# A change to a kernel

A Trainium2 kernel in Tile. Each change is traced through the code before it is run; then its result is given, and at the end why.

## The inputs

From the reference program:

~~~python
kernel_name = 'mk_gnn_preln_d1_gnn_r8_0cdbfd'
_drawn_inputs = setup_inputs
def setup_inputs(seed: int=0):
    np.random.seed(seed)
    _w = jnp.asarray
    def _rec_inputs():
        import jax
        import jax.numpy as jnp
        _gk = jax.random.key(seed)
        x = -0.0008691 + 1 * jax.random.normal(jax.random.fold_in(_gk, 1), (6250, 128), jnp.float32)
        _s = jax.random.randint(jax.random.fold_in(_gk, 2), (100000,), 0, 6250, jnp.int32)
        _d = jax.random.randint(jax.random.fold_in(_gk, 3), (100000,), 0, 6250, jnp.int32)
        _loop = jnp.arange(6250, dtype=jnp.int32)
        src = jnp.concatenate([_s, _d, _loop])
        dst = jnp.concatenate([_d, _s, _loop])
        _o = jnp.argsort(dst, stable=True)
        src = src[_o]
        dst = dst[_o]
        return (x, src, dst)
    x, src, dst = _rec_inputs()
    def _L0_gnn_setup():
        import jax, jax.numpy as jnp
        import numpy as np
        N_NODES = 1250
        N_EDGES = 80000
        IN_CH = 128
        OUT_CH = 128
        key = jax.random.key(seed)
        k1, k2, k3, k4 = jax.random.split(key, 4)
        x = jax.random.normal(k1, (N_NODES, IN_CH), dtype=jnp.float32)
        edge_index = jax.random.randint(k2, (2, N_EDGES), 0, N_NODES, dtype=jnp.int64)
        bound = 1.0 / np.sqrt(2 * IN_CH)
        W = jax.random.uniform(k3, (OUT_CH, 2 * IN_CH), dtype=jnp.float32, minval=-bound, maxval=bound)
        b = jax.random.uniform(k4, (OUT_CH,), dtype=jnp.float32, minval=-bound, maxval=bound)
        return {'x': x, 'W': W, 'b': b, 'edge_index': edge_index}
    _L0_gnn_all = _L0_gnn_setup()
    _L0_gnn_in = {k: v for k, v in _L0_gnn_all.items() if k in ('W', 'b')}
    del _L0_gnn_all
    return {'x': x, 'src': src, 'dst': dst, 'L0_gnn_W': _L0_gnn_in['W'], 'L0_gnn_b': _L0_gnn_in['b']}
def setup_inputs(seed=0):
    import zlib
    import numpy as np
    out = dict(_drawn_inputs(seed))
    spreads = {}
    factors = {}
    for name, (base, spread) in spreads.items():
        noise = np.random.default_rng([zlib.crc32(name.encode()), seed]).standard_normal(out[name].shape)
        drawn = base * np.exp(spread * noise) if base else spread * noise
        out[name] = jnp.asarray(drawn.astype(out[name].dtype))
    for name, factor in factors.items():
        out[name] = (out[name] * factor).astype(out[name].dtype)
    return out
~~~

## The kernel

This version passes the check below. Parts that the changes do not touch are left out, as marked.

~~~python
import math
from contextlib import ExitStack
import concourse.bass as bass
import concourse.tile as tile
from concourse import mybir
from concourse.masks import make_identity
F32 = mybir.dt.float32
F32R = mybir.dt.float32r
F16 = mybir.dt.float16
BF16 = mybir.dt.bfloat16
I32 = mybir.dt.int32
I16 = mybir.dt.int16
AF = mybir.ActivationFunctionType
ALU = mybir.AluOpType
PSUM = bass.MemoryType.PSUM
DRAM = bass.MemoryType.DRAM
P = 128
FMAX = float.fromhex("0x1.fffffep+127")
FMAXR = float.fromhex("0x1.ffep+127")
VMAX = 1.0e30
WMAX = 1.0e30
EPS = 1e-5
MAGIC = 12582912.0
L = 125
LD = 49
WIN = 1792
NBLK = WIN // P
HWIN = 1024
SH = 41
# ... lines 30 to 36 stand in the diff
LEAD = 20
AHEAD = 36
# ... lines 39 to 45 stand in the diff
DB = PB + 13
H = NBLK // 2
def divisor_near(n, target, most):
    return min((d for d in range(1, most + 1) if n % d == 0), key=lambda d: abs(d - target))
def gnn_kernel(tc, x, src, dst, W, b, out):
    nc = tc.nc
    N, C = x.shape
    E = src.shape[0]
    Q = N // L
    assert C == P and Q * L == N and Q <= 50 and P * LD >= N and E >= 2 * HWIN and N < 1 << DB - PB
    KROW = 50
    GQ = 10
    NG = GR // U
    assert GR % U == 0 and GR + OV <= ST and NS <= ST and 2 * WIN <= 1 << PB
    STEP = round(E * LD / N)
    LASTD = N - (P - 1) * LD
    PARTS = ((0, 112), (112, L))
    deg = E / N
    near = [min(max(round((P * i + P / 2) / deg - WN / 2), 0), LD - WN) for i in range(NBLK)]
    DPARTS = ((0, 4, 126), (4, 8, 162), (8, 12, 196), (12, 16, 234), (16, 20, 268), (20, 24, 298), (24, 28, 320), (28, 32, 350),
              (32, LD, GR + 1))
    LATED = DPARTS[-1][0]
    SG = Q - MG
    V = nc.vector
    G_ = nc.gpsimd
    A_ = nc.scalar
    T_ = nc.tensor
    S_ = nc.sync
    NPAD = P * LD
    LN_ = P // TL * TL
    NT_LAST = P - LN_
    NL = N - LN_ * LD
    RB = 2 * LD
    def at(ap, offset, pattern):
        return bass.AP(tensor=ap.tensor, offset=ap.offset + offset, ap=pattern)
    def gather(o, table, idx, behind=None):
        i = G_.indirect_dma_start(out=o, out_offset=None, in_=table,
                                  in_offset=bass.IndirectOffsetOnAxis(ap=idx, axis=0))
        if behind is not None:
            tc.add_manual_dep(i.ins, behind.ins.name,
                              mybir.DependencyInfo(mybir.DependencyClass.Sync, mybir.DependencyReason.DATA))
    def iota(o, pattern, base, mult):
        G_.iota(o, pattern=pattern, base=base, channel_multiplier=mult, allow_small_or_imprecise_dtypes=True)
    with ExitStack() as ctx:
        const = ctx.enter_context(tc.tile_pool(name="const", bufs=1))
        dram = ctx.enter_context(tc.tile_pool(name="dram", bufs=1, space=DRAM))
        Bt = dram.tile([NPAD, C], F32, name="Bt")
        LE = dram.tile([NT_LAST * LD, 1], I32, name="LE")
        SC = dram.tile([2, 1], I32, name="SC")
        LT = dram.tile([P * ST, 1], I32, name="LT")
        M = dram.tile([P * (GR + 2), C], F32, name="M")
        M_v = M.rearrange("(k p) c -> p k c", p=P)
        bad = const.tile([1, 1], I32, name="bad")
        ident = const.tile([P, P], F32, name="ident")
        wT = const.tile([P, 2 * C], F32, name="wT")
        bb = const.tile([L, C], F32, name="bb")
        eps = const.tile([L, 1], F32, name="eps")
        with ExitStack() as body:
            body.enter_context(tc.manual_schedule())
            keep = body.enter_context(tc.tile_pool(name="keep", bufs=1))
            identb = keep.tile([P, P], BF16, name="identb")
            Bp = keep.tile([L + 1, 2, Q, C], F32R, name="Bp")
            Sel = keep.tile([P, Q, L + 1], F16, name="Sel")
            acc = keep.tile([P, Q * (L + 1)], F32, name="acc")
            X = keep.tile([P, Q * C], F32, name="X")
            IQ = keep.tile([P, Q], BF16, name="IQ")
            IW = keep.tile([P, WN, 2], BF16, name="IW")
            IL = keep.tile([P, NBLK, LD], BF16, name="IL")
            nlo = keep.tile([P, NBLK], F32, name="nlo")
            T3 = keep.tile([P, 4, WIN], BF16, name="T3")
            TD, TV = (T3[:, i].rearrange("p (r t) -> p r t", t=2) for i in range(2))
            TQ = T3[:, 2:].rearrange("p i r -> p (i r)").rearrange("p (r t) -> p r t", t=2)
            Vb = [keep.tile([P, 512], F16, name=f"Vb{i}") for i in range(2)]
            Vf = [keep.tile([P, 512], F16, name=f"Vf{i}") for i in range(2)]
            zero = keep.tile([P, 2 * C], BF16, name="zero")
            ridx = keep.tile([P, GR], I32, name="ridx")
            slim = keep.tile([P, GR], F32, name="slim")
            lane_dl = keep.tile([P, NS], I32, name="lane_dl")
            badc = keep.tile([P, 32], F32, name="badc")
            ones = keep.tile([P, P], F32, name="ones")
# ... lines 126 to 151 left out
            def gather_row(behind=None):
                k = state["gathered"]
                if k < GR:
# ... lines 155 to 177 left out
            for u_ in (1, 0):
                homes[u_] = []
                for w_ in (SQ, WN):
                    n_ = units[u_][1] * w_ * NBLK
                    h_ = early_b[:, at_:at_ + n_]
                    homes[u_].append(h_.rearrange("p (r w) -> p r w", w=w_) if w_ == SQ else
# ... lines 184 to 187 left out
            def pieces(u_):
                l0, nl = units[u_]
                OHQ, OHD = homes[u_]
# ... lines 191 to 214 left out
            def mats(u_, a, z):
                l0, nl = units[u_]
                t, off = divmod(l0, TL)
                n = cols[t]
                if off == 0 and a == 0:
                    if t > 0:
                        pvs[t] = loop["ps_v"].tile([P, 512], F32, name="pv")
                OHQ, OHD = homes[u_]
                pv = pvs[t][:, :n].rearrange("q (l d) -> q l d", d=LD)
                for j in range(a, min(z, nl // 2 * NBLK)):
                    l, i = j // NBLK * 2, j % NBLK
                    r = (l // 2 * NBLK + i) * 2
                    w = OHQ[:, r:r + 2].rearrange("p s q -> p (s q)")
                    r = (l // 2 * H + i // 2) * 2
                    m = OHD[:, r:r + 2, :, i % 2]
                    if l0 + l + 2 < P:
                        todo = ((pv[:, off + l:off + l + 2, near[i]:near[i] + WN], m),)
                    else:
                        todo = ((pv[:, off + l, near[i]:near[i] + WN], m[:, 0]),
                                (pv[:, off + l + 1], loop["OHL"][:, i]))
                    for o, m in todo:
                        T_.matmul(o, w, m, start=off + j == 0, stop=True, skip_group_check=True)
            def square(t):
# ... lines 238 to 241 left out
                for j in range(2):
                    src_ = pv[SQ * j:SQ * j + Q, :, j]
                    k0, k1 = SQ * j, SQ * j + Q
                    ops.append((v[:Q, :, j], src_, AF.Identity, shift_u[k0:k1]))
                    ops.append((v[SQ:SQ + Q, :, j], src_, AF.Square, shift_f[k0:k1]))
                ops.append((Vf[t % 2][:Q, :n], Vb[t % 2][:Q, :n], AF.Identity, shift_v[:Q, 1:]))
                ops.append((Vf[t % 2][SQ:SQ + Q, :n], Vb[t % 2][:Q, :n], AF.Square, shift_v[:Q, :1]))
# ... lines 249 to 254 left out
            with ExitStack() as pre:
# ... lines 256 to 316 left out
                for a, z, o in ((0, MG, -SG), (MG, SG, MG), (SG, Q, 0)):
# ... lines 318 to 421 left out
                for r in range(2):
                    S_.dma_start(Bp[L:L + 1, r, :SG].bitcast(F32), at(frow, r * C, [list(frow.ap[0]), [0, SG], [1, C]]))
                    S_.dma_start(Bp[L:L + 1, r, SG:].bitcast(F32), at(frow, C, [list(frow.ap[0]), [0, MG], [1, C]]))
                S_.dma_start(M_v[:, 0], none)
                for j, w_ in enumerate((swin, dwin)):
# ... lines 427 to 463 left out
                def apart():
                    V.tensor_copy(bs[:, :P], spread.pop("p")[:1, :P])
# ... lines 466 to 475 left out
                NP_ = Q // 2
                steps = [dict() for _ in range(NP_)]
# ... lines 478 to 512 left out
                def remainder(k):
                    pm = steps[k].pop("pm")
# ... lines 515 to 524 left out
                for k in range(NP_ + 2):
                    for f, n in ((turn, k), (product, k - 1), (first_b, k - 1), (remainder, k - 2), (staged, k - 1)):
                        if 0 <= n < NP_:
                            micro.append((n if f is turn else -1, lambda f=f, n=n: f(n),
                                          {turn: 0.25, product: 1.02, remainder: 0.13}.get(f, 0.0)))
                def ln(n):
                    for _ in range(min(n, len(micro))):
# ... lines 532 to 534 left out
                        micro.pop(0)[1]()
# ... lines 536 to 570 left out
                def count(w, e=None, first=False, last=False):
# ... lines 572 to 578 left out
                    queue.append(mm)
                    return e
                def flush(keep_):
                    while len(queue) > keep_:
                        queue.pop(0)()
# ... lines 584 to 606 left out
                V.tensor_scalar(count(negb, first=True), qn, 2.0 * MG, None, op0=ALU.is_lt)
# ... lines 608 to 624 left out
                for g, i in ((1, -1), (2, 4), (3, 9), (4, 14)):
                    q0, qh, q1 = g * GQ, g * GQ + GQ // 2, g * GQ + GQ
                    if g > 1:
                        among[i].append(lambda a=q0, z=qh: moments(a, z))
                    among[i + 1].append(lambda a=qh, z=q1: moments(a, z))
                    among[i + 2].append(lambda g=g, a=q0, z=q1: later.__setitem__(g, scales(a, z)))
                    among[i + 4].append(lambda g=g: settled(g))
# ... lines 632 to 640 left out
                for j in range(Q // GQ):
# ... lines 642 to 644 left out
                    among[(0, 1, 4, 8, 12)[j]].append(put_x)
                for i in range(10):
                    among[24 + i].append(lambda i=i: sels(i))
                for i, lag in enumerate(lags):
# ... lines 649 to 691 left out
                def spread_a():
                    p = spread.pop("n")
                    V.tensor_scalar_add(rows[:, 0, :P], p[:1, :P], -float(GR))
# ... lines 695 to 698 left out
                    V.scalar_tensor_tensor(rows[:, 3, :P], lrow, float(GR - OV - ST), rows[:, 3, :P], op0=ALU.add, op1=ALU.add)
                    V.tensor_scalar_max(rows[:, 3, :P], rows[:, 3, :P], 0.0)
                    V.tensor_scalar(badc[:1, 3:4], rows[:, 1, P + 1:P + 2], 0.0, None, op0=ALU.is_gt)
                def spread_c():
                    p = spread["c"] = ps_m.tile([P, 512], F32, name="pm")
                    for j, (r, o) in enumerate(((3, 0), (1, 1), (1, 2))):
                        T_.matmul(p[:, j:j + 1], rows[:, r, o:o + P], ones[:1, :1], start=True, stop=True)
                def spread_b():
                    p = spread.pop("c")
                    V.tensor_copy(cols_, p[:, :1])
                    V.tensor_copy(over_, p[:, 1:2])
                    V.tensor_scalar(lim, over_, -1.0, float(GR), op0=ALU.mult, op1=ALU.add)
# ... lines 711 to 723 left out
                def turned(t, h, *todo):
                    pt = dup.rearrange("p (j l) -> p j l", l=P)
                    a, z = ((0, 8), (8, NBLK))[h]
                    for j in range(a, z):
                        if t is TD:
                            T_.matmul(pt[:, j], one_b[:1], near_b[:1, j:j + 1].to_broadcast([1, P]), start=True, stop=False)
                        for m, (e, w) in enumerate(todo):
# ... lines 731 to 755 left out
                def build(u_):
                    for f in pieces(u_):
                        paced(f())
                    mats(u_, 0, UL * NBLK)
# ... lines 760 to 764 left out
                def clear(o):
                    A_.copy(o[:, :, Q:], zero[:, :SQ - Q].rearrange("p (o n) -> p o n", o=1).to_broadcast([P, o.shape[1], SQ - Q]))
                def clear_early(u_):
                    clear(homes[u_][0])
# ... lines 769 to 773 left out
                rest = {i: [] for i in range(12)}
                both = [(t, h, todo) for t, todo in ((TD, ((dlc, identb),)), (TV, ((vm, identb), (low, negL))),
                                                     (TQ, ((dups, sgI), (name, halfI)))) for h in (0, 1)]
                turns = [lambda t=t, h=h, todo=todo: turned(t, h, *todo) for t, h, todo in both]
                rest[0] += [spread_0, spread_a, lambda: rest_of(3, lambda: kept(1024), lambda: kept(1536), turns[0]), spread_c]
                rest[1] += [spread_b, lambda: rest_of(3, *turns[1:4]), lambda: rest_of(-(-len(micro) // 5), *turns[4:])]
                rest[5] += [load_first]
                rest[6] += [lambda: clear_early(0), lambda: own_last(0), lambda: own_last(1), lambda: own_last(2),
                            lambda: own_last(3), lambda: clear_early(1)]
                rest[7] += [begin_rows, lambda: build(0), lambda: A_.activation(scrap, less, AF.Copy, accum_out=badc[:, 0:1])]
                rest[8] += [lambda: build(1), first_own] + [lambda j=j: feats(0, j) for j in range(6)]
                for i in range(11):
                    step = pass_(i)
                    if i > 7:
                        paced(step)
                    for f in rest[i]:
                        f()
                tail_ = mask[:, :NS]
                V.tensor_scalar(tail_, kk, nres, float(63 << DB), op0=ALU.is_gt, op1=ALU.mult)
                V.tensor_tensor(pk[:, :NS], pk[:, :NS], tail_, ALU.bitwise_or)
                S_.dma_start(LT.rearrange("(p s) o -> p (s o)", p=P), pk[:, :ST])
                assert state["gathered"] < LEAD
                while state["gathered"] < LEAD:
                    gather_row()
                first, part, moved, sd = (X.bitcast(I32)[:, GB * U * C + j * OV:GB * U * C + (j + 1) * OV + (j == 3)]
                                          for j in range(4))
                V.tensor_copy(part, pk[:, GR - OV:GR])
                V.tensor_scalar(ridx[:, R0:GR - OV], pk[:, R0:GR - OV], PB, (1 << DB - PB) - 1, op0=ALU.logical_shift_right,
                                op1=ALU.bitwise_and)
                V.tensor_scalar(lane_dl, pk[:, :NS], DB, None, op0=ALU.logical_shift_right)
                gather(first, LT[:, :], cols_[:, 0:1])
                V.tensor_scalar(moved, kk[:, :OV], ovm, None, op0=ALU.is_gt)
                def limits(s, dl):
                    n_ = s.shape[-1]
                    V.tensor_tensor(s, dl[:, 1:n_ + 1], dl[:, :n_], ALU.is_equal)
                    V.tensor_scalar(s, s, -0.5, FMAX, op0=ALU.add, op1=ALU.mult)
                limits(slim[:, 1:GR - OV], lane_dl)
                V.tensor_copy(sd[:, :1], lane_dl[:, GR - OV - 1:GR - OV])
                dl_b = dlc.rearrange("p (b s) -> p b s", s=P)
                V.tensor_copy(edge[:, 0], dl_b[:, :, 0])
                V.tensor_scalar(edge[:, 1], dl_b[:, :, P - 1], float(LD), 1.0 - WN, op0=ALU.min, op1=ALU.add)
                S_.dma_start(bb, at(b, 0, [[0, L], [1, C]]))
            with ExitStack() as main:
                Rp = main.enter_context(tc.tile_pool(name="Rp", bufs=1))
                R = Rp.tile([P, LD, C], F32, name="R")
                mid = ExitStack()
                hot = mid.enter_context(tc.tile_pool(name="hot", bufs=1))
                ohp = mid.enter_context(tc.tile_pool(name="ohp", bufs=6))
                two = mid.enter_context(tc.tile_pool(name="two", bufs=2))
                ps_z = mid.enter_context(tc.tile_pool(name="ps_z", bufs=3, space=PSUM))
                ps_s = mid.enter_context(tc.tile_pool(name="ps_s", bufs=2, space=PSUM))
                ps_v = mid.enter_context(tc.tile_pool(name="ps_v", bufs=1, space=PSUM))
                OHQs = [hot.tile([P, m * NBLK, SQ], BF16, name=f"OHQ{m}") for m in (UL, TL - UL)]
                OHDs = [hot.tile([P, m * H, WN, 2], BF16, name=f"OHD{m}") for m in (UL, TL - UL)]
                loop["OHL"] = hot.tile([P, NBLK, LD], BF16, name="OHL")
                loop["ps_v"] = ps_v
                for u_ in range(2, len(units)):
                    homes[u_] = (OHQs[u_ % 2], OHDs[u_ % 2])
                own_b = {}
                def load_own(t):
                    c0 = tiles[t][0] * LD
                    nb = cols[t] // 98
                    own_b[t] = two.tile([98, 5, C], F32, name="ownb", bufs=1)
                    S_.dma_start(own_b[t][:, :nb], Bt[c0:c0 + cols[t]].rearrange("(k r) c -> r k c", r=98))
                def put_own(t):
                    c0 = tiles[t][0] * LD
                    z = ps_z.tile([P, 512], F32, name="z")
                    for k in range(cols[t] // 98):
                        T_.transpose(z[:, k * 98:k * 98 + 98], own_b[t][:, k], ident[:98, :98])
                    A_.copy(acc[:, c0:c0 + cols[t]], z[:, :cols[t]])
                spare_x = X[:, GB * U * C + 4 * OV + 2:]
                plan = {}
                between = []
                fill = {"most": 6}
                tm = {"pe": 0.0, "dve": 0.0, "act": 0.0, "pool": 0.0}
                land = [0.0] * LEAD
                def spend(e, t, after=0.0):
                    tm[e] = max(tm[e], after) + t
                    return tm[e]
                def at_pair(p, i, f, pe=0.0, act=0.0, dve=0.0):
# ... lines 854 to 861 stand in the diff
                    if p % 2 == 0:
                        for u_, i, due_ in ((p + 3, 0, 9), (p + 4, 10, 23)):
                            if u_ < len(units):
                                costs = (0.62, 0.62, 0.59, 0.59, 0.68, 0.68) if units[u_][1] == UL else (0.43, 0.43, 0.41, 0.41, 0.48, 0.48)
                                at_pair(p, i, lambda u_=u_, costs=costs: (between.extend(zip(pieces(u_), costs)), fill.update(most=6)))
                                for j in range(due_ - 5, due_ + 1):
                                    at_pair(p, j, lambda n=due_ - j: fill.update(most=n))
                for t in range(NT - 1):
                    at_pair(2 * t, 1, lambda t=t: load_own(t + 1))
                    at_pair(2 * t + 1, 4, lambda t=t: put_own(t + 1), pe=0.42, act=0.57)
                def moments_known():
                    for v, op, o in ((VMAX, ALU.is_lt, badc[:L, 16:17]), (-VMAX, ALU.is_gt, badc[:L, 17:18])):
                        V.tensor_scalar(fl[:L, :Q], mv[:, :, 1], v, None, op0=op, op1=ALU.add, accum_out=o)
                        V.tensor_scalar(o, o, -1.0, float(Q), op0=ALU.mult, op1=ALU.add)
                def lists_known():
                    V.tensor_scalar(badc[:, 2:3], nres, float(NS), None, op0=ALU.is_gt)
                    V.tensor_scalar(badc[:, 4:5], over_, float(OV), None, op0=ALU.is_gt)
                    V.tensor_tensor(own_n[:, :2], own_n[:, :2], own_n[:, 2:], ALU.add)
                    V.tensor_tensor(own_n[:, :1], own_n[:, :1], own_n[:, 1:2], ALU.add)
                    V.tensor_tensor(badc[:, 6:7], own_n[:, :1], cnt_x, ALU.not_equal)
                def edges_known():
                    V.tensor_tensor(fl[:, :NBLK], edge[:, 0], nlo, ALU.is_lt)
                    V.tensor_tensor(fl[:, NBLK:2 * NBLK], edge[:, 1], nlo, ALU.is_gt)
                    V.tensor_reduce(badc[:, 7:8], fl[:, :2 * NBLK], axis=mybir.AxisListType.X, op=ALU.add)
                    V.tensor_tensor(badc[:, 7:8], badc[:, 7:8], body_m, ALU.mult)
                def handed():
                    V.copy_predicated(part, moved, first)
                    V.tensor_scalar(ridx[:, GR - OV:], part, PB, (1 << DB - PB) - 1, op0=ALU.logical_shift_right,
                                    op1=ALU.bitwise_and)
                    V.tensor_scalar(sd[:, 1:], part, DB, None, op0=ALU.logical_shift_right)
                    V.scalar_tensor_tensor(sd[:, 1:], moved, 64.0, sd[:, 1:], op0=ALU.mult, op1=ALU.add)
                    limits(slim[:, GR - OV:], sd)
                at_pair(0, 2, moments_known, dve=0.8)
                at_pair(0, 4, lists_known, dve=0.8)
                at_pair(0, 6, edges_known, dve=0.6)
                at_pair(1, 4, handed, dve=1.4)
                at_pair(0, 1, lambda: clear(OHQs[0]), act=1.2)
                at_pair(0, 3, lambda: clear(OHQs[1]), act=0.9)
                twos = [*range(MG), *range(SG, Q)]
# ... lines 901 to 907 stand in the diff
                def one_hots(t, i):
                    n = cols[t]
                    both = []
                    for j in range(2):
                        both.append([])
                        for f, q in slots[i // 2][j]:
                            z = ps_z.tile([P, 512], F32, name="z")
                            oh = ohp.tile([L + 1, TL * LD], F32R, name="oh")
                            T_.matmul(z[:L + 1, :n], Sel[:, order[i // 2][j]], f[t % 2][:, :n], start=True, stop=True)
                            A_.activation(oh[:, :n], z[:L + 1, :n], AF.Relu)
                            tm["oh"] = spend("act", 0.475, spend("pe", n * 0.43e-3))
                            both[-1].append((oh, q))
                    return both
                oh = one_hots(*pairs[0])
                for f in pieces(2):
                    f()
                spend("dve", 4.0)
                acc2 = None
                to_get = [(d, k1) for d0, d1, k1 in DPARTS[:-1] for d in range(d0, d1)]
                acc_v = acc[:, :P * LD].rearrange("c (p d) -> c d p", d=LD)
                FS = (0, 4, 8, 12, 16, 20, 24, 28, 32, 36, 40, 43, 46, LD)
                done = [len(pairs) - j for j in (24, 22, 21, 19, 18, 16, 15, 13, 12, 10, 8, 6, 4)]
                wait, early = 2, 30
                span_ = len(pairs) - early
                own_pe = []
                for k, (t, i) in enumerate(pairs):
                    n = sum(len(x) for x in slots[i // 2])
                    own_pe.append((n * 0.43e-3 + 2 * n * 0.457e-3) * cols[t] + sum(x[1] for x in plan.get((t, i // 2), ())))
                own_pe.append(0.0)
                def get_rows(limit):
                    n = 0
                    while state["ends"] and to_get and n < limit and state["ran"] >= min(to_get[0][1] + U, GR):
                        d, k1 = to_get.pop(0)
                        gather(R[:, d], M[:(k1 + 1) * P, :], last_e[:, d:d + 1])
                        spend("pool", 1.26)
                        n += 1
                def one_row():
                    step = stream_step()
                    spend("dve", 0.265)
                    for _ in range(1 + (state["ran"] % 8 == 0)):
                        if state["gathered"] < min(state["ran"] + AHEAD, (state["ran"] // U + GB) * U, GR):
                            gather_row(step)
                            land.append(spend("pool", 1.26, tm["dve"]) + 2.0)
                    if state["ran"] % 3 == 0:
                        get_rows(1)
                def one_piece():
                    f, c = between.pop(0)
                    f()
                    spend("dve", c)
                def fill_in(k):
                    due = GR * (k + 1 - wait) / (span_ - wait)
                    until = tm["pe"] + own_pe[k + 1]
                    def row():
                        n = state["ran"]
                        if n >= GR or not (n < due - 3 or n < due + 8 and n < state["gathered"] and land[n] <= tm["dve"]):
                            return False
                        one_row()
                        return True
                    apart = not row()
                    while between and (apart or len(between) > fill["most"] or state["ran"] < due - 1 or tm["dve"] + 0.4 < until):
                        one_piece()
                        apart = False
                        if state["ran"] < due + 2 or tm["dve"] + 0.2 < until:
                            if not row():
                                break
                    while state["ran"] < min(due - 4, GR):
                        one_row()
                def more_rows(to):
                    while state["ran"] < min(to, GR):
                        one_row()
                def find_ends():
                    e1 = ends
                    w = spare_x[:, NS // 2:NS // 2 + 4 * LD].rearrange("p (j d) -> p j d", d=LD)
                    V.tensor_scalar(ends, ends, -0.5, 0.5 * NS, op0=ALU.mult, op1=ALU.add)
                    for j, (d0, d1, k1) in enumerate(DPARTS[:-1]):
                        V.tensor_scalar(badc[:, 24 + j:25 + j], e1[:, d1:d1 + 1], float(k1), None, op0=ALU.is_gt)
                    V.tensor_tensor(badc[:, 11:12], e1[:, LATED:LATED + 1], lim, ALU.is_gt)
                    has, late, cross, idx = (w[:, j] for j in range(4))
                    lo, hi = e1[:, :LD], e1[:, 1:]
                    V.tensor_tensor(has, hi, lo, ALU.is_gt)
                    V.tensor_scalar(late, hi, lim, None, op0=ALU.is_gt)
                    V.scalar_tensor_tensor(cross, lo, lim, late, op0=ALU.is_lt, op1=ALU.mult)
                    V.scalar_tensor_tensor(idx, late, jump, hi, op0=ALU.mult, op1=ALU.add)
                    V.tensor_tensor(hi, idx, cross, ALU.mult)
                    V.tensor_reduce(over_, hi, axis=mybir.AxisListType.X, op=ALU.add)
                    for j, v in enumerate((lim, over_)):
                        V.tensor_scalar(mend_i[:, j:j + 1], v, float(P), lane, op0=ALU.mult, op1=ALU.add)
                    V.tensor_scalar(hi, idx, -1.0, GR + 1.0, op0=ALU.mult, op1=ALU.add)
                    V.tensor_tensor(hi, hi, cross, ALU.mult)
                    V.tensor_tensor(idx, idx, hi, ALU.add)
                    V.scalar_tensor_tensor(idx, idx, float(P), has, op0=ALU.mult, op1=ALU.mult)
                    V.tensor_scalar(last_e, idx, lane, None, op0=ALU.add)
                    S_.dma_start(LE.rearrange("(p d) o -> p (d o)", p=NT_LAST), last_e[LN_:])
                    S_.dma_start(nat, LE.rearrange("(b r) o -> r (b o)", r=RB))
                    state["ends"] = True
                def finish(g):
                    d0, d1 = FS[g], FS[g + 1]
                    m = d1 - d0
                    p = ps_v.tile([P, 512], F32, name="pv")
                    for j in range(m):
                        T_.transpose(p[:LN_, j * C:(j + 1) * C], acc_v[:, d0 + j, :LN_], ident)
                    r = R[:LN_, d0:d1]
                    V.tensor_tensor(r, r, p[:LN_, :m * C].rearrange("p (d c) -> p d c", c=C), ALU.max)
                    if g % 2 or d1 == LD:
                        d0 = FS[g - g % 2]
                        G_.dma_start(out=at(out, d0 * C, [[LD * C, LN_], [1, (d1 - d0) * C]]), in_=R[:LN_, d0:d1], accum_op=ALU.add)
                def judge():
                    z = ps_z.tile([P, 512], F32, name="z")
                    T_.matmul(z[:1, :32], ones[:, :1], badc, start=True, stop=True)
# ... lines 1017 to 1023 stand in the diff
                    n = cols[t]
                    c0 = tiles[t][0] * LD
                    if i == 0:
                        acc2 = two.tile([P, 2, TL * LD], F32, name="acc2", bufs=1)
                    oh_at = oh_next
                    nxt = one_hots(*pairs[k + 1]) if k + 1 < len(pairs) else None
                    for f, pe_, act_, dve_ in plan.get((t, i // 2), ()):
                        f()
                        spend("act", act_, spend("pe", pe_) if pe_ else 0.0)
                        spend("dve", dve_)
                    ps = ps_s.tile([P, 2, 512], F32, name="ps")
                    for j in range(2):
                        todo = [(Bp[:, e, q], o) for o, q in oh[j] for e in range(2)]
                        for m, (w, o) in enumerate(todo):
                            T_.matmul(ps[:, j, :n], w, o[:, :n], start=m == 0, stop=m == len(todo) - 1)
                    oh_next = tm["oh"]
                    spend("pe", sum(len(x) for x in oh) * 2 * n * 0.457e-3, max(oh_at, tt_at[0]))
                    tt_at = (tt_at[1], spend("dve", n * 2 / 0.96e3 + 0.07, tm["pe"]))
                    a = acc2[:, :, :n]
                    if i == 0:
                        o = acc[:, c0:c0 + n].rearrange("c (o n) -> c o n", o=1).to_broadcast([P, 2, n])
                        V.tensor_tensor(a, ps[:, :, :n], o, ALU.max)
                    else:
                        V.tensor_tensor(a, a, ps[:, :, :n], ALU.max)
                    fill_in(k)
                    if k == len(pairs) - early:
                        more_rows(GR)
                        get_rows(LATED)
                        for j, t_ in enumerate((mend, none)):
                            gather(t_, M[:(GR + 1) * P, :], mend_i[:, j:j + 1])
                    if k == len(pairs) - early + 5:
                        V.tensor_tensor(mend, mend, none, ALU.max)
                        S_.dma_start(M_v[:, GR + 1], mend)
                        for d in range(LATED, LD):
                            gather(R[:, d], M[:, :], last_e[:, d:d + 1])
                    if k == len(pairs) - early + 16:
                        nb = NT_LAST // 2
                        R2 = two.tile([RB, 5, C], F32, name="ownb", bufs=1)[:, :nb]
                        xn = X[:RB, :nb * C].rearrange("p (b c) -> p b c", c=C)
                        for j in range(nb):
                            gather(R2[:, j], M[:, :], nat[:, j:j + 1])
                        for b0, b1, r1 in ((0, nb - 1, RB), (nb - 1, nb, NL - (nb - 1) * RB)):
                            S_.dma_start(xn[:r1, b0:b1], at(out, (LN_ * LD + b0 * RB) * C, [[C, r1], [RB * C, b1 - b0], [1, C]]))
                    if k in done:
                        finish(done.index(k))
                        spend("dve", 0.6, spend("pe", 0.5))
                    oh = nxt
                    if i == Q - 2:
                        spend("dve", 0.57)
                        V.tensor_tensor(acc[:, c0:c0 + n], acc2[:, 0, :n], acc2[:, 1, :n], ALU.max)
                    if k in ends_at:
                        c = ends_at.index(k)
                        dump = spare_x[:, :NS // 2].bitcast(BF16)
                        A_.activation(dump, lane_dl, AF.Sign, scale=2.0, bias=nbias[:, c:c + 1],
                                      accum_out=ends[:, c:c + 1])
                        spend("act", 0.8)
                    if k == ends_at[-1] + 2:
                        find_ends()
                        spend("dve", 4.5)
                    if k == ends_at[-1] + 6:
                        judge()
                p = ps_z.tile([P, 512], F32, name="z")
                nb = NT_LAST // 2
                for j in range(nb):
                    T_.transpose(p[:RB, j * C:(j + 1) * C], acc[:, LN_ * LD + j * RB:LN_ * LD + j * RB + RB], ident)
                V.tensor_tensor(R2, R2, p[:RB, :nb * C].rearrange("p (b c) -> p b c", c=C), ALU.max)
                V.tensor_tensor(R2, R2, xn, ALU.add)
                for e, b0, b1, r1 in ((S_, 0, nb // 2, RB), (A_, nb // 2, nb - 1, RB), (A_, nb - 1, nb, NL - (nb - 1) * RB)):
                    e.dma_start(at(out, (LN_ * LD + b0 * RB) * C, [[C, r1], [RB * C, b1 - b0], [1, C]]), R2[:r1, b0:b1])
                mid.close()
        EB = divisor_near(E, P, P)
        beyond = nc.values_load(bad[0:1, 0:1], min_val=0, max_val=1 << 24)
        with tc.If(beyond > 0):
            with tc.tile_pool(name="any", bufs=1) as pool, tc.tile_pool(name="any2", bufs=2) as work, \
                    tc.tile_pool(name="ps_a", bufs=2, space=PSUM) as ps_a:
                BT = pool.tile([P, N], F32, name="BT")
                best = pool.tile([P, N], F32, name="best")
                V.memset(best, -FMAX)
                for n in range(Q):
                    t = work.tile([L, C], F32, name="t")
# ... lines 1104 to 1145 left out
def kernel(**inputs):
# ... lines 1147 to 1151 left out
    for name in _INS:
        a = np.ascontiguousarray(inputs[name])
        arrays[f"in_{name}"] = a
        args.append(nc.dram_tensor(f"in_{name}", a.shape, mybir.dt.from_np(a.dtype), kind="ExternalInput").ap())
    args.append(nc.dram_tensor("out_x", inputs["x"].shape, F32, kind="ExternalOutput").ap())
# ... lines 1157 to 1160 left out
~~~

## The check

Each version is built for the chip and then run in the instruction-level simulator with its race detector on. The run must end, and the outputs must be finite and agree with the reference within bounds. A version can fail by a data race, a semaphore race, a deadlock, NaN or inf, wrong values, a read of memory that it has not written, or a refusal by the build. The simulator fills memory that was never written with NaN and refuses most reads of bytes that still belong to an earlier tile. Tile gives a tile its slot at its first write; tiles of one tag take their slots in the order in which the code first writes them, while other ready work may be reordered; a deadlock over slots is found when the kernel is built.

## Change 1, to the kernel above

~~~diff
--- before.py
+++ after.py
@@ -30,7 +30,7 @@
 NS = 472
 ST = 576
 OV = 136
-GR = 390
+GR = 384
 R0 = 32
 U = 6
 GB = 7
@@ -39,7 +39,7 @@
 TL = 10
 UL = 6
 MID = 62
-MG = 5
+MG = 6
 SQ = 64
 WN = 14
 PB = 12
@@ -854,8 +854,8 @@
                     plan.setdefault((p // 2, i + 12 * (p % 2)), []).append((f, pe, act, dve))
                 for p in range(2 * NT):
                     if p + 2 < len(units):
-                        for j, i in enumerate((0, 2, 3, 5) if p % 2 else (2, 4, 5, 7, 9, 10)):
-                            at_pair(p, i, lambda u_=p + 2, j=j: mats(u_, 7 * j, 7 * j + 7), pe=0.39)
+                        for j, i in enumerate((0, 1, 2, 4) if p % 2 else (0, 2, 4, 6, 8, 10)):
+                            at_pair(p, i, lambda u_=p + 2, j=j: mats(u_, 7 * j, 7 * j + 7), pe=0.2)
                         if p % 2:
                             for j in range(6):
                                 at_pair(p, 6 + j, lambda t=(p + 2) // 2, j=j: feats(t, j), act=0.46 if j < 4 else 0.7)
@@ -901,7 +901,7 @@
                 ones_ = list(range(MG, SG))
                 order = []
                 for k in range(Q // 2):
-                    order.append([twos.pop(0) if k % 5 in (1, 3) and twos else ones_.pop(0), ones_.pop(0)])
+                    order.append([twos.pop(0) if k % 2 and twos else ones_.pop(0), ones_.pop(0)])
                 assert not twos and not ones_
                 slots = [[((Vf, SG + x % SG), (Vb, SG - 1 - x % SG)) if x < MG or x >= SG else ((Vb, SG - 1 - x),) for x in o] for o in order]
                 pairs = [(t, i) for t in range(NT) for i in range(0, Q, 2)]
@@ -1017,7 +1017,7 @@
                     bsum = two.tile([1, 1], F32, name="bsum", bufs=1)
                     V.tensor_reduce(bsum, z[:1, :32], axis=mybir.AxisListType.X, op=ALU.add)
                     V.tensor_copy(bad, bsum)
-                ends_at = [k for k in range(4, len(pairs)) if k % NP_ in (0, 2, 4, 5, 7, 9, 10, 12, 14, 15, 24)][:LD + 1]
+                ends_at = [k for k in range(4, len(pairs)) if k % NP_ in (0, 2, 4, 6, 8, 10, 12, 14, 15, 17, 24)][:LD + 1]
                 tt_at = (0.0, 0.0)
                 oh_next = tm["oh"]
                 for k, (t, i) in enumerate(pairs):
~~~

### Trace

1. The hunks in order:
   - `GR = 390` becomes 384. This touches `ridx`, `slim`, the row count of `M`, the last entry of `DPARTS`, `R0:GR - OV` and `due`.
   - `MG = 5` becomes 6. This touches `SG`, `Bp` slices, `twos`, `ones_` and `slots`.
   - The `mats` placements move: odd p to (0, 1, 2, 4), even p to (0, 2, 4, 6, 8, 10), with a new pe cost. They touch `OHQs`, `OHDs` and tag `pv` of `ps_v`.
   - `order` takes a doubled step on every odd k. This touches `ohp` and `ps_z`.
   - `ends_at` gets new residues, touching `ends`, `find_ends` and `judge`.

2. GR. 384 % 6 = 0, so NG = 64. GR + OV = 520, within ST = 576. The `M` view needs index GR + 1 = 385 and has GR + 2 = 386 blocks. The early `DPARTS` limits stop at 350, and `min(to_get[0][1] + U, GR)` gives at most 356. `ridx[:, GR - OV:]` and `part` are both 136 wide. A lane that overflows further is reported through `badc[:, 4:5]` and reaches `tc.If(beyond > 0)`. Parts of the spreading code are left out, but no printed line breaks.

3. MG. Q = 50, so SG = 44. `twos` holds 0..5 and 44..49, 12 values. `ones_` holds 6..43, 38 values. There are 12 odd k below 25, which use 12 + 12; the 13 even k use 26. 12 + 26 = 38, so `assert not twos and not ones_` holds. Slot indices: x = 0 gives Vf 44 and Vb 43; x = 49 gives Vf 49 and Vb 38; x = 6 gives Vb 37; x = 43 gives Vb 0. All stay inside `Bp`. The lines filling the `Bp` planes use MG and SG symbolically, with some left out.

4. Does tag `oh` run short? An odd step holds 3 tiles and an even step 2, so two adjacent steps hold 5 at most, and `ohp` has 6. This closes on `bufs=6`.

5. `ends_at`. Tile 0 supplies 4, 6, 8, 10, 12, 14, 15, 17, 24, nine values. Tiles 1 to 3 supply 33, making 42. Tile 4 supplies 0 to 14 in steps of 2, the last at k = 114. That is 50 = LD + 1. `find_ends` runs at 116 and `judge` at 120, both below 295, where `more_rows(GR)` runs. Closed.

6. `mats` counts. A 6-lane unit has 3 · 14 = 42 matmul steps, covered by six calls of 7. A 4-lane unit has 28, covered by four calls. The key is `(p // 2, i + 12 * (p % 2))`, so even p now starts at plan index 0 and odd p at 12, ending at 16. The coverage is complete.

7. Is a one-hot piece still missing when its matmul is emitted? For unit p + 4 the pieces enter at index 10. `fill["most"]` falls 5, 4, 3, 2, 1, 0 over indices 18 to 23. Even when `if not row(): break` fires, each `fill_in` runs one piece first. Six pieces are therefore gone by index 23, before the next tile's index 0. Unit p + 3 is done by index 9, before 12. The reuse of `OHQs[0]` at index 10 follows the last `mats`, because the pieces are emitted in `fill_in`, after the plan's calls of that index.

8. Is `pv` free at index 0? The last `feats` of the previous tile are at 6 + 5 + 12 = 23 of the tile before, so the single slot of `ps_v` can be released. Closed.

9. First trip, t = 0, i = 0. `plan[(0, 0)]` now contains `mats(2, 0, 7)`, with `homes[2] = (OHQs[0], OHDs[0])`. Its first weight operand is `OHQ[:, r:r + 2].rearrange("p s q -> p (s q)")` with r = 0. This reads all SQ = 64 columns of each row, 50..63 included. Who writes those columns? `clear` does: `A_.copy(o[:, :, Q:], zero...)`. For this tile it is scheduled by `at_pair(0, 1, lambda: clear(OHQs[0]), act=1.2)`, hence at k = 1. The only writer before the loop is `for f in pieces(2): f()`, which makes the one-hots. Its body is partly left out, but the separate `clear(homes[u_][0])` for the early units shows that the padding is written apart.

10. Can scheduling repair that order? Tile draws dependencies from program order. The read at k = 0 precedes the ScalarE write at k = 1, so that edge makes the copy wait for the matmuls, never the reverse. Formerly the first call was at index 2, after index 1. `OHQs[0]` is a fresh `hot` tile with one buffer, so no earlier pass through this unit's buffer cleared it.

11. The other tile: `OHQs[1]` is cleared at index 3 and first used at index 12. That one is in order.

12. The deciding defect is certain on every schedule: seven steps of TensorE weights take padding columns 50..63 that were never written, or still hold bytes of the closed `body` pools. The memory check should meet this before any output is compared. The remaining doubt is the omitted part of `pieces`, should it write the padding as well.

Verdict before the run: it reads memory that it has not written, or goes out of bounds (chance of passing: 5 in 100).

### Result

The version read memory that it had not written, or went out of bounds.

~~~text
RuntimeError: Attempt to read data for sbuf tensor OHQ6_1529 (id: 105) accessed memory that's potentially conflicting with
  - dwin_240 (line 370, 
~~~

## Trying a fix

Step 9 found it: `OHQ6_1529` is `OHQs[0]`, its padding unwritten at index 0. The bytes still belong to `dwin_240` (line 370); the message is cut there. The repair must clear before `mats(2, 0, 7)`; `at_pair(0, 0, ...)` would append too late. `OHQs[1]` is in order.

~~~diff
--- before.py
+++ after.py
@@ -896,5 +896,6 @@
                 at_pair(0, 6, edges_known, dve=0.6)
                 at_pair(1, 4, handed, dve=1.4)
-                at_pair(0, 1, lambda: clear(OHQs[0]), act=1.2)
+                clear(OHQs[0])
+                spend("act", 1.2)
                 at_pair(0, 3, lambda: clear(OHQs[1]), act=0.9)
                 twos = [*range(MG), *range(SG, Q)]
~~~

The copy now stands before `pieces(2)` and the pair loop, so columns 50 to 63 are written before the first weight read and Tile makes that read wait. `zero` belongs to `keep` and is still live. The copy must wait for older users of the bytes, all earlier in the program, so no cycle follows. The earlier `spend` moves some stream rows. The left-out lines using `MG` and `GR` remain a risk. Chance of passing: 85 in 100.

The patched version passed the check.

The run confirms that clearing `OHQs[0]` ahead of the pair loop is enough for the check, with the change's hunks intact; none of them was tested alone, and the patched version was not run on a chip. It cures the fault and gives up the copy's place at index 1. The forecast's "The earlier `spend` moves some stream rows" is an expectation: no run counted moved rows. No further place in the printed lines shows the slip.

## Why change 1 failed

In most reads an operand counts in full, padding included: a one-time write of its padding then has to precede the first read in program order. The rule comes from the check's refusal of bytes that still belong to an earlier tile. Before the change the first even-p `mats` call stood at index 2, behind the clear at index 1. The message names no columns, but the patch moves only the write of `o[:, :, Q:]`, which shows that they are the padding.

On a chip (not run) the printed code points to no harm. Each weight column feeds only its own output partition, and `square` reads `pv[SQ * j:SQ * j + Q]`, so partitions 50..63 and 114..127 of `pv` are not used there. Part of `square` is left out.

The trace in hindsight. Step 9 decided it, and step 10 holds: Tile could not reverse the order. Step 12 names the wrong stack in "the closed `body` pools": `body` is still open around the pair loop, which is why `zero` from `keep` can be read there. Line 370, where `dwin_240` is made, lies in the `with ExitStack() as pre` block, which is closed before `hot` is opened. Steps 2, 3 and 9 rested partly on left-out lines. The runs settle step 12's doubt: `pieces` does not initialise everything that the first `mats` reads. The patched version keeps the new `GR`, `MG`, `mats` placements, `order` and `ends_at`, which supports steps 2 to 8 in the simulator as a whole.

To carry over. When a change moves a consumer to an earlier place in a hand-written schedule, list every writer of the full operand, padding columns included, and compare the first read's index with each one-time clear's index; at equal indices, compare the order in which the two are appended.
